# A change to a kernel

A Trainium2 kernel in raw Bass. Each change is traced through the code before it is run; then its result is given, and at the end why.

## The inputs

From the reference program:

~~~python
kernel_name = 'mk_adj_resnorm_d4_adj_r2_2a14a9'
~~~

The reference program's inputs, by name, type and shape:

~~~text
x: float32 [16, 512, 64]
adj: float32 [16, 512, 512]
nodemask: bool [16, 512]
L0_gnn_W1: float32 [64, 128]
L0_gnn_b1: float32 [128]
L0_gnn_W2: float32 [128, 64]
L0_gnn_b2: float32 [64]
L1_gnn_kernel: float32 [64, 64]
L2_gnn_gamma: float32 [64]
L2_gnn_beta: float32 [64]
L2_gnn_W: float32 [64, 64]
L2_gnn_b: float32 [64]
L3_gnn_W1: float32 [64, 64]
L3_gnn_b1: float32 [64]
L3_gnn_W2: float32 [64, 64]
L3_gnn_b2: float32 [64]
L3_gnn_W_ih: float32 [192, 64]
L3_gnn_b_ih: float32 [192]
L3_gnn_W_hh: float32 [192, 64]
L3_gnn_b_hh: float32 [192]
~~~

## The kernel

This version passes the check below. Parts that the changes do not touch are left out, as marked.

~~~python
from contextlib import ExitStack
import concourse.bass as bass
from concourse import mybir
ALU = mybir.AluOpType
ACT = mybir.ActivationFunctionType
DT = mybir.dt
F32, F16, BF16, U16, I16, I32, U8 = DT.float32, DT.float16, DT.bfloat16, DT.uint16, DT.int16, DT.int32, DT.uint8
B, N, C, H = 16, 512, 64, 128
P = 128
NT = N // P
PAIRS = B // 2
G = 16
# ... lines 13 to 15 left out
K = 6
# ... lines 17 to 21 left out
GROUPS = C // 8
STEEP = 64.0
MASKS = 2 * NT - 1
DEEP = 4
UNITS = K * GROUPS
PER_TILE = UNITS // NT
TURNS = K + K // 2
# ... lines 29 to 53 left out
def hold(eng, sem, value, passed):
    eng.wait_ge(sem, value)
    eng.sem_inc(passed, 1)
def half(g, h):
    return [(q, g * SLOTS + q, g) for q in range(h * SLOTS // 2, (h + 1) * SLOTS // 2)]
def build(nc, x_in, adj_in, mask_in, w0a, b0a, w0b, b0b, k1, gamma, beta, w2, b2,
          w3a, b3a, w3b, b3b, w_ih, b_ih, w_hh, b_hh, out):
    ctx = ExitStack()
    with ctx:
        def sb(name, shape, dt):
            return ctx.enter_context(nc.sbuf_tensor(name, shape, dt))
        def sem(name):
            return ctx.enter_context(nc.semaphore(name))
        parts_d = nc.dram_tensor("parts_d", [3, B, C, N], BF16, kind="Internal").ap()
        adjt_d = nc.dram_tensor("adjt_d", [B, P, NT, N], BF16, kind="Internal").ap()
# ... lines 69 to 79 stand in the diff
        k1_s = sb("k1_s", [C, C], F32)
        rank_t = sb("rank_t", [P, NT, B, C], F16)
# ... lines 82 to 90 left out
        with ExitStack() as bank_ctx:
            ring = [bank_ctx.enter_context(nc.psum_tensor(f"ring{i}", [P, 512], F32)) for i in range(2)]
# ... lines 93 to 100 stand in the diff
            def ss(name, shape, dt):
                return sort_ctx.enter_context(nc.sbuf_tensor(name, shape, dt))
# ... lines 103 to 120 left out
        def sb(name, shape, dt):
            return first_ctx.enter_context(nc.sbuf_tensor(name, shape, dt))
        eye = sb("eye", [P, NT, N], BF16)
        upper = sb("upper", [P, N], BF16)
        group_end = sb("group_end", [P, G, C], F16)
# ... lines 126 to 132 stand in the diff
        iota_m = sb("iota_m", [P, 2], I32)
# ... lines 134 to 143 stand in the diff
        adj_l = sb("adj_l", [P, NT, N], BF16)
        neigh_t = sb("neigh_t", [P, NT, N], BF16)
# ... lines 146 to 148 left out
        small_u = sb("small_u", [P, 4, NT], U16)
        mult3 = sb("mult3", [P, NT, 3], U16)
        low3 = sb("low3", [P, NT, 3], U16)
        frac3 = sb("frac3", [P, NT, 3], U16)
# ... lines 153 to 176 stand in the diff
        stats = sb("stats", [P, NT, 6], F32)
        moments = sb("moments", [P, NT, 2], F32)
        inv = sb("inv", [P, 2, NT], F32)
        first_ctx.close()
        sb = outer
# ... lines 182 to 204 left out
        last_dev = sb("last_dev", [P, B, NT], F32)
        names = """x_loaded w_loaded const cdone xT_ps xT_ev step_done stay_done swap_ready swap_used parts_ready
# ... lines 207 to 213 stand in the diff
            gate_ps rz_ready cand_ready new_ready graph_done last_var last_dev_ready tile_done""".split()
        S = {n: sem(n) for n in names}
        adjs_in = [sem(f"adjs_in{q}") for q in range(SLOTS)]
        block = ctx.enter_context(nc.Block())
        flat = "p a b -> p (a b)"
        def xb(b):
            return x_all[:, :, b, :]
        @block.sync
# ... lines 222 to 228 stand in the diff
                             (b3a_s[:, :], b3a.rearrange("(c o) -> c o", o=1)), (w3b_s[0:C, :], w3b),
                             (w3b_s[C:C + 1, :], b3b.rearrange("(o c) -> o c", o=1)),
# ... lines 231 to 234 left out
                sp.dma_start(dst, src).then_inc(S["w_loaded"], 16)
            for s in range(3):
                sp.wait_ge(S["parts_ready"], s + 1)
                for h in range(2):
                    sp.dma_start(parts_d[s].rearrange("(a h) c n -> h c a n", h=2)[h], parts[C * h:C * h + C, s]).then_inc(S["parts_out"], 16)
            def load_adj(b):
                sp.dma_start(adj_f[:, :, :], adj_in[b].rearrange("(t p) n -> p t n", p=P)).then_inc(S["adj_loaded"], 16)
            sp.wait_ge(S["parts_out"], 96)
            load_adj(0)
            def body(b, look):
                if look is not None:
# ... lines 246 to 248 left out
                    for q in range(4):
                        for s in range(3):
                            sp.dma_start(table[32 * q:32 * q + 32, s, :, 16 * q:16 * q + 16],
                                         parts_d[s, look].rearrange("(g q) (a e) -> q a g e", q=4, e=16)[q]).then_inc(S["table_in"], 16)
                    hold(sp, S["adj_out"], 16 * look + 16, S["sp_passed"])
                    sp.dma_start(adj_l[:, :, :], adjt_d[look]).then_inc(S["adjl_in"], 16)
                if b is not None:
# ... lines 256 to 262 stand in the diff
            body(1, 0)
            with sp.Fori(2, B - 1) as b:
# ... lines 265 to 267 left out
            sp.wait_ge(S["l1_done"], 1)
            with sp.Fori(0, B // SLOTS) as g0:
                b0 = g0 * SLOTS
                for q in range(SLOTS):
                    b = b0 + q
                    hold(sp, S["graph_done"], b + 1, S["sp_passed"])
                    sp.dma_start(adj_s[q][:, :, :], adjt_d[b]).then_inc(adjs_in[q], 16)
            for t in range(NT):
                sp.wait_ge(S["tile_done"], t + 1)
                sp.dma_start(out.rearrange("b (t p) c -> t p b c", p=P)[t], x_all[:, t]).then_inc(S["out_done"], 16)
            sp.wait_ge(S["out_done"], 64)
        @block.gpsimd
        def _(g):
            n = [0]
            def made(ins):
                ins.then_inc(S["const"], 1)
                n[0] += 1
            def here():
                g.wait_ge(S["const"], n[0])
            made(g.memset(ident[:, :], 0.0))
            made(g.iota(place[:, :], [[1, N]], base=0, channel_multiplier=0, allow_small_or_imprecise_dtypes=True))
            made(g.memset(ones_row[:, :], 1.0))
            here()
            made(g.affine_select(out=ident[:, :], in_=ident[:, :], compare_op=ALU.not_equal, fill=1.0, base=0,
# ... lines 292 to 297 stand in the diff
            g.drain().then_inc(S["cdone"], 1)
            g.wait_ge(S["parts_out"], 96)
# ... lines 300 to 308 stand in the diff
            made(g.memset(below[:, :, :, (G - 1) * C:], 1.0))
            made(g.memset(one_u[:, :], 1.0))
            made(g.iota(group_end[:, :, :], [[SPAN, G], [0, C]], base=SPAN, channel_multiplier=0, allow_small_or_imprecise_dtypes=True))
            made(g.iota(half_id[:, :, :, :], [[1, 2], [2, G], [0, C]], base=0, channel_multiplier=0, allow_small_or_imprecise_dtypes=True))
            made(g.iota(group_tag[:, :, :], [[1024, G], [0, C]], base=0, channel_multiplier=0, allow_small_or_imprecise_dtypes=True))
# ... lines 314 to 327 left out
            made(g.affine_select(out=sel_a2, in_=sel_a2, compare_op=ALU.is_ge, fill=0.0, base=31,
                                 pattern=[[-1, C * 32]], channel_multiplier=32))
            made(g.affine_select(out=sel_a[:, :], in_=sel_a[:, :], compare_op=ALU.is_ge, fill=0.0, base=31 - C * 32,
                                 pattern=[[-1, C * 32]], channel_multiplier=32))
            made(g.affine_select(out=sel_b[:, :], in_=sel_b[:, :], compare_op=ALU.is_ge, fill=0.0, base=15,
                                 pattern=[[-1, P * 16]], channel_multiplier=16))
            made(g.affine_select(out=sum16[:, :], in_=sum16[:, :], compare_op=ALU.is_ge, fill=0.0, base=15,
# ... lines 335 to 340 stand in the diff
            g.drain().then_inc(S["cdone"], 1)
        @block.tensor
        def _(pe):
            mm, tp = nc.tensor.matmul, nc.tensor.transpose
# ... lines 345 to 363 left out
            def turn_adj(b):
                for j in range(NT):
                    for i in range(NT):
                        if j == 0:
                            pe.wait_ge(S["adjb_ready"], NT * b + i + 1)
# ... lines 369 to 372 left out
            def graph(b, l):
                pe.wait_ge(S["neighT_ready"], b + 1)
                for i in range(NT):
                    for j in range(NT):
                        ins = mm(nb_sum[:, i:i + 1], neigh_t[:, j, P * i:P * i + P], ones_b[:, :], start=(j == 0), stop=(j == NT - 1))
# ... lines 378 to 383 stand in the diff
                        ins = mm(ring[i % 2][:, P * j:N], neigh_t[:, j, P * i:P * i + P], upper[:, 0:N - P * j], start=(j == 0), stop=(j == NT - 1))
                    ins.then_inc(S["cnt_ps"], 1)
                    if l is not None and i in (1, 2):
# ... lines 387 to 410 left out
            def spread(l, u):
                k, g8 = divmod(u, GROUPS)
                at, row = 32 * 8 * g8, (k % 2) * C + 8 * g8
                if u:
                    pe.wait_ge(S["near_ready"], UNITS * l + u)
                mm(bcast[:, 2, :], sel_b[:, 16 * row:16 * row + P], idx_bt[:, k // 2, :], start=True, stop=True).then_inc(S["place_ps"], 1)
                if u:
                    pe.wait_ge(S["hot_ready"], UNITS * l + u)
                mm(bcast[:, 0, :], sel_a[:, at:at + P], idx_t[:, k, :], start=True, stop=True)
                mm(bcast[:, 1, :], sel_a[:, at + P:at + 2 * P], idx_t[:, k, :], start=True, stop=True).then_inc(S["bc_ps"], 1)
            def lookup(l, u):
                k, g8 = divmod(u, GROUPS)
                if u == 0:
                    pe.wait_ge(S["table_in"], 192 * l + 192)
                pe.wait_ge(S["hot_ready"], UNITS * l + u + 1)
                if u >= 2:
                    pe.wait_ge(S["prod_ready"], UNITS * l + u - 1)
                for h in range(2):
                    for s in range(3):
# ... lines 430 to 449 stand in the diff
                    ins = mm(ring[0][:, C * i:C * i + C], ones_row[:, :], b0b_s[:, :], start=False, stop=True)
                ins.then_inc(S["y_ps"], 1)
                hold(pe, S["x1_ready"], l + 1, S["pe_passed"])
                for i in range(NT):
                    ins = tp(ring[1][0:C, P * i:P * i + P], pre[:, i, :], ident[:, :])
                ins.then_inc(S["fx_ps"], 1)
                pe.wait_ge(S["fx_ev"], 2 * l + 2)
# ... lines 457 to 461 left out
                for i in range(NT):
                    for j in range(NT):
                        for s in range(3):
                            ins = mm(ring[1][:, C * i:C * i + C], adj_l[:, j, P * i:P * i + P], split3[:, s, j, :],
                                     start=(j == 0 and s == 0), stop=(j == NT - 1 and s == 2))
                    ins.then_inc(S["g_ps"], 1)
            def body(b, l, more=True):
# ... lines 469 to 485 stand in the diff
                    lookup(l, 0)
# ... lines 487 to 495 stand in the diff
                        if b is not None and i + 1 < NT and q % 2 == 1:
                            chunk(b, i + 1, q // 2)
                        if l is not None:
# ... lines 499 to 508 stand in the diff
                        pe.wait_ge(S["cw_ev"], NT * CW * b + NT * CW)
                    dense(l)
                if b is not None:
                    if more:
                        turn_adj(b + 1)
                    pe.wait_ge(S["idx_ready"], b + 1)
                    if more:
                        pe.wait_ge(S["adjT_ev"], NT * b + 2 * NT)
                    for u in range(TURNS):
# ... lines 518 to 525 stand in the diff
            body(0, None)
            with pe.Fori(1, B - 1) as b:
                body(b, b - 1)
            body(B - 1, B - 2, more=False)
# ... lines 530 to 542 left out
            mm(bank[2][C:C + 1, 0, 0:C], bn_s[:, 3:4], w2_s[:, :], start=True, stop=True).then_inc(S["b2f_ps"], 1)
# ... lines 544 to 548 left out
            def stage(new, old):
# ... lines 550 to 552 left out
                for q, b, g in old:
                    hold(pe, S["ht_ev"], b + 1, S["pe_passed"])
                    mm(bank[q][0:C, 0, :], w3a_s[:, :], cur_t[q][0:C, :], start=True, stop=True).then_inc(S["m1_ps"], 1)
# ... lines 556 to 583 left out
                for q, b, g in old:
                    pe.wait_ge(S["msg_ev"], b + 1)
                    for i in range(NT):
                        dst = bank[q][:, i // 2, 256 * (i % 2):256 * (i % 2) + 256]
# ... lines 588 to 598 left out
        def _(act):
            run = nc.scalar.activation
            for t in range(1, NT, 2):
                act.dma_start(x_all[:, t], x_in.rearrange("b (t p) c -> t p b c", p=P)[t]).then_inc(S["x_loaded"], 16)
# ... lines 603 to 609 stand in the diff
            stays = 0
            for n, (p, r, d, m, at) in enumerate(steps):
                if r:
                    act.wait_ge(S["step_done"], n)
                    wait(act, S["stay_done"], stays)
                    for src, dst in zip(staying(keys[n % 2], p, d), staying(keys[1 - n % 2], p, d)):
# ... lines 616 to 619 left out
            for e, (p, r, d, m, at) in enumerate(reversed(steps)):
                if e >= 2:
                    act.wait_ge(S["swap_used"], e - 1)
                run(swap[:, e % 2, 0:PAIRS * m * p], swapped[:, at:at + PAIRS * m * p], ACT.Copy).then_inc(S["swap_ready"], 1)
            for a in range(PAIRS):
                act.wait_ge(S["rankT_ps"], a + 1)
                run(rank_t[:, :, 2 * a:2 * a + 2, :].rearrange("p t b c -> p t (b c)"),
                    ring[a % 2][:, :].rearrange("p (t q) -> p t q", t=NT), ACT.Copy).then_inc(S["rankT_ev"], 1)
            def convert(b):
# ... lines 629 to 633 left out
                for i in range(NT):
                    run(adj_b[:, i, :], adj_f[:, i, :], ACT.Copy, accum_out=rowsum[:, b, i:i + 1]).then_inc(S["adjb_ready"], 1)
                if not (isinstance(b, int) and b == 0):
                    act.wait_ge(S["adj_out"], 16 * b)
                for j in range(NT):
                    act.wait_ge(S["adjT_ps"], NT * b + j + 1)
                    run(adj_t[:, j, :], bcast[:, j % 2, :].bitcast(BF16)[:, 0:N], ACT.Copy).then_inc(S["adjT_ev"], 1)
            def chunk(b, i, n):
# ... lines 642 to 648 left out
                dst = cnt2[:, i % 2, 512 * n:512 * n + 512] if n < 2 else words[:, n // 2, 512 * (n % 2):512 * (n % 2) + 512]
                run(dst, ring[u % 2][:, :], ACT.Copy).then_inc(S["cw_ev"], 1)
            def mask(b, i, h, k):
                if k == 0:
                    act.wait_ge(S["limit_ready"], b + 1)
                    act.wait_ge(S["cw_ev"], NT * CW * b + CW * i + 2)
                    wait(act, S["mask_used"], 2 * (NT * b + i - 1) + h + 1)
# ... lines 656 to 660 left out
            def spread(l, u):
                act.wait_ge(S["place_ps"], UNITS * l + u + 1)
                if u >= DEEP:
                    act.wait_ge(S["prod_ready"], UNITS * l + u - DEEP + 1)
                run(near[:, u % DEEP], bcast[:, 2, :], ACT.Copy).then_inc(S["near_ready"], 1)
                act.wait_ge(S["bc_ps"], UNITS * l + u + 1)
# ... lines 667 to 673 stand in the diff
                run(inv[:, 0, :], small[:, 14, :], ACT.Sqrt).then_inc(S["sd_ready"], 1)
                act.wait_ge(S["z_ready"], 3 * l + 2)
                run(inv[:, 1, :], small[:, 13, :], ACT.Sqrt).then_inc(S["sd_ready"], 1)
                act.wait_ge(S["fx_ps"], 2 * l + 2)
                run(feat_t[:, :], ring[1][0:C, :], ACT.Copy).then_inc(S["fx_ev"], 1)
                act.wait_ge(S["z_ready"], 3 * l + 3)
# ... lines 680 to 685 stand in the diff
                    for n in range(CW):
                        chunk(b, 0, n)
                        if n == 1 and l is not None:
                            spread(l, 2)
                elif l is not None:
# ... lines 691 to 705 left out
                if l is not None:
                    dense(l)
                if b is not None:
                    if more:
# ... lines 710 to 716 stand in the diff
                body(b, b - 1)
            body(B - 1, B - 2, more=False)
            body(None, B - 1)
            act.wait_ge(S["wT_ps"], 1)
            run(wih_s[0:C, :], bank[0][0:C, 0, 0:3 * C], ACT.Copy).then_inc(S["w23_ready"], 1)
            run(whh_s[0:C, :], bank[0][0:C, 0, 3 * C:6 * C], ACT.Copy).then_inc(S["w23_ready"], 1)
            run(root[:, :, :], rowsum[:, :, :], ACT.Sqrt).then_inc(S["roots2"], 1)
            act.wait_ge(S["bn_var"], 1)
            run(bn_s[:, 1:2], bn_s[:, 0:1], ACT.Sqrt).then_inc(S["bn_dev"], 1)
            def stage(new, old):
                for q, b, g in old:
                    act.wait_ge(S["ht_ps"], b + 1)
                    run(cur_t[q][0:C, :], bank[q][0:C, 1, :], ACT.Copy).then_inc(S["ht_ev"], 1)
                for q, b, g in old:
                    act.wait_ge(S["m1_ps"], b + 1)
                    run(mid_t[q][0:C, :], bank[q][0:C, 0, :], ACT.Relu, bias=b3a_s[:, :]).then_inc(S["m1_ev"], 1)
                for q, b, g in new:
                    act.wait_ge(S["xt_ps"], b + 1)
                    run(cur_t[q][0:C, :], bank[q][0:C, 0, :], ACT.Copy).then_inc(S["xt_ev"], 1)
                for q, b, g in old:
                    act.wait_ge(S["msg_ps"], b + 1)
                    run(msg_t[q][0:C, :], bank[q][0:C, 0, :], ACT.Relu).then_inc(S["msg_ev"], 1)
                for q, b, g in new:
                    act.wait_ge(S["var_ready"], b + 1)
                    run(dev[q][:, 1, :], dev[q][:, 0, :], ACT.Sqrt).then_inc(S["dev_ready"], 1)
                for q, b, g in old:
                    act.wait_ge(S["gate_ps"], b + 1)
                    run(gate[q][:, :, :], bank[q][:, :, :].rearrange("p k (i n) -> p (k i) n", i=2)[:, :, 0:2 * C], ACT.Sigmoid).then_inc(S["rz_ready"], 1)
                for q, b, g in old:
                    act.wait_ge(S["cand_ready"], b + 1)
                    run(cand[q][:, :, :], scl[q][:, :, :], ACT.Tanh).then_inc(S["new_ready"], 1)
# ... lines 748 to 754 left out
            run(last_dev[:, :, :], last_mom[:, 1], ACT.Sqrt).then_inc(S["last_dev_ready"], 1)
        @block.vector
        def _(dve):
            v = nc.vector
            tt, ts, stt = v.tensor_tensor, v.tensor_scalar, v.scalar_tensor_tensor
            count = [0]
            def did(ins):
                ins.then_inc(S["dve_chain"], 1)
                count[0] += 1
                return count[0]
# ... lines 765 to 767 left out
            def then(ins):
                need(did(ins))
            def restart():
                need(count[0])
                dve.sem_clear(S["dve_chain"])
                count[0] = 0
            def tell(name):
                need(count[0])
                v.engine_nop().then_inc(S[name], 1)
# ... lines 777 to 800 left out
            for e, (p, r, d, m, at) in enumerate(reversed(steps)):
# ... lines 802 to 806 left out
                tt(de, de, sw, ALU.mult).then_inc(S["swap_used"], 1)
# ... lines 808 to 812 left out
            tell("rank_ready")
# ... lines 814 to 816 left out
            did(v.tensor_copy(iota_a[:, :], iota_m[:, 0:1]))
# ... lines 818 to 824 stand in the diff
            def rank_bits(b):
# ... lines 826 to 831 left out
            def members(b, j):
# ... lines 833 to 841 left out
                tt(halves, halves, rank_u[:, 1, j].unsqueeze(1).to_broadcast([P, 2 * G, C]), ALU.mult).then_inc(S["member_ready"], 1)
            nb, en, f1, f2, s1, s2 = (small[:, n, :] for n in range(6))
            def graph(b):
                members(b, 0)
                dve.wait_ge(S["adjb_ready"], NT * b + NT)
# ... lines 847 to 849 left out
                tell("neighT_ready")
                members(b, 1)
                members(b, 2)
# ... lines 853 to 858 stand in the diff
                then(ts(f2, small_u[:, 1, :], 2.0, 1.0, ALU.mult, ALU.add))
                did(tt(f1, f1, en, ALU.mult))
                then(tt(f2, f2, en, ALU.mult))
                did(ts(s1, f1, -1.0, None, ALU.add))
                then(ts(s2, f2, -1.0, None, ALU.add))
                for i in range(NT):
# ... lines 865 to 869 left out
                    tt(drop1[:, i, :], drop1[:, i, :], drop2[:, :], ALU.add).then_inc(S["drop_ready"], 1)
                members(b, 3)
                for j in range(NT):
                    dve.wait_ge(S["rs_ps"], NT * b + j + 1)
                    then(stt(out=kept_t[:, j, :], in0=ring[j % 2][:, :], scalar=0.0, in1=neigh_t[:, j, :], op0=ALU.is_equal, op1=ALU.mult))
                    tt(kept_t[:, j, P * j:P * j + P], kept_t[:, j, P * j:P * j + P], eye[:, j, P * j:P * j + P], ALU.add).then_inc(S["kept_ready"], 1)
                dve.wait_ge(S["nv_ps"], b + 1)
                for t in range(3):
                    did(ts(mult3[:, :, t], nv_sum, float(t + 1), -float(t + 1), ALU.mult, ALU.add))
# ... lines 879 to 885 stand in the diff
                for t in range(3):
                    did(ts(weight[:, :, t, 1], frac3[:, :, t], QW[t] / 4, None, ALU.mult))
                need(count[0])
                for t in range(3):
                    did(ts(weight[:, :, t, 0], weight[:, :, t, 1], -1.0, QW[t], ALU.mult, ALU.add))
# ... lines 891 to 916 stand in the diff
                    for q in range(PER_TILE):
                        unit(l, u + q)
                    return
                cnt = cnt2[:, i % 2]
# ... lines 921 to 930 left out
                for h in range(2):
# ... lines 932 to 935 left out
                    if h == 0:
                        dve.wait_ge(S["cw_ev"], NT * CW * b + CW * i + CW)
                        did(tt(change[:, :, 0:last], words[:, :, 0:last], words[:, :, C:], ALU.bitwise_xor))
                        v.tensor_copy(change[:, :, last:], words[:, :, 0:C]).then_inc(S["tile_read"], 1)
# ... lines 940 to 943 left out
                    for w in range(3):
# ... lines 945 to 947 left out
                        else:
                            ins.then_inc(S["mask_used"], 1)
                        if w + 1 >= early:
                            unit(l, at + w + 1)
                    dve.wait_ge(S["mask_used"], 2 * (NT * b + i) + h + 1)
                    a = picked[:, :, :, :].rearrange("p w k n -> p (w k) n")
                    n = G * C // 2
                    while n > C:
                        then(tt(a[:, :, 0:n], a[:, :, 0:n], a[:, :, n:2 * n], ALU.bitwise_xor))
                        if n >= G * C // 4:
                            unit(l, at + (4 if n == G * C // 2 else 5))
                        n //= 2
                    did(tt(result[:, :, i, 3 * h:3 * h + 3, :], picked[:, :, :, 0:C], picked[:, :, :, C:2 * C], ALU.bitwise_xor))
            big = NT * K * C
            def r3(n):
                return result[:, n].rearrange("p t k c -> p (t k c)")
            pool9 = picked[:, :, :, :].rearrange("p w k n -> p (w k n)")
            more = change[:, :, :].rearrange(flat)
            tmp = [pool9[:, big * n:big * n + big] for n in range(6)] + [more[:, big * n:big * n + big] for n in range(2)] + [words[:, 0:2, :].rearrange(flat)[:, 0:big]]
            def pop(word, x2, x4, x8, t):
                then(ts(t, word, 1, 0x5555, ALU.logical_shift_right, ALU.bitwise_and))
                then(tt(x2, word, t, ALU.subtract))
                did(ts(t, x2, 2, 0x3333, ALU.logical_shift_right, ALU.bitwise_and))
                then(ts(x4, x2, 0x3333, None, ALU.bitwise_and))
                then(tt(x4, x4, t, ALU.add))
                then(ts(t, x4, 4, None, ALU.logical_shift_right))
                then(tt(t, t, x4, ALU.add))
                then(ts(x8, t, 0x0F0F, None, ALU.bitwise_and))
            cx, wl, wh = r3(0), r3(1), r3(2)
            x2, x4, x8, t, r, bit, sh, blk, t2 = tmp
# ... lines 978 to 982 left out
            def bits_first():
# ... lines 984 to 993 left out
                then(ts(t.bitcast(I16), bit, -1.0, None, ALU.mult))
                q3 = "p (q c) -> p q c"
                x16 = idx[:, :, :, 0, :].rearrange("p t k c -> p (t k) c")
# ... lines 997 to 1003 stand in the diff
                did(tt(t, t, bit, ALU.mult))
                then(ts(sh, bit, 3, None, ALU.logical_shift_left))
# ... lines 1006 to 1019 left out
            def norm_a():
# ... lines 1021 to 1026 left out
                then(ts(small[:, 14, :], moments[:, :, 1], EPS, None, ALU.add))
                tell("z_ready")
            def norm_b():
                then(v.reciprocal(inv[:, 0, :], inv[:, 0, :]))
# ... lines 1031 to 1041 stand in the diff
                    did(stt(out=pre[:, i, :], in0=ring[0][:, C * i:C * i + C], scalar=mask_t[:, i, bass.ds(l, 1)], in1=x_all[:, i, l, :], op0=ALU.mult, op1=ALU.add))
                need(count[0])
# ... lines 1044 to 1077 left out
            def body(b, l):
                if b is not None:
                    graph(b)
                for i in range(NT):
                    select(b, i, l)
# ... lines 1083 to 1090 stand in the diff
                    ffn_end(l)
                if b is not None:
                    pop(wl, x2, x4, x8, t)
                if l is not None:
# ... lines 1095 to 1099 left out
                if b is not None:
                    bits_third()
                    tell("idx_ready")
                if l is not None:
                    gcn_end(l)
                restart()
# ... lines 1106 to 1113 stand in the diff
                    did(v.memset(t[q][C:C + 1, :], 1.0))
            tell("l1_done")
# ... lines 1116 to 1153 left out
            def stage(new, old, done):
# ... lines 1155 to 1169 left out
                for q, b, g in new:
# ... lines 1171 to 1177 left out
                    ts(dev[q][:, 0, :], mom[q][:, :, 1], EPS, None, ALU.add).then_inc(S["var_ready"], 1)
                for q, b, g in new:
                    then(tt(cur[q][:, :, :], cur[q][:, :, :], spread_of(mom[q][:, :, 0]), ALU.subtract))
                for q, b, g in new:
                    dve.wait_ge(S["dev_ready"], b + 1)
                    then(v.reciprocal(dev[q][:, 1, :], dev[q][:, 1, :]))
                    tt(cur[q][:, :, :], cur[q][:, :, :], spread_of(dev[q][:, 1, :]), ALU.mult).then_inc(S["x3_ready"], 1)
                for q, b, g in old:
# ... lines 1186 to 1189 left out
                    tt(scl[q][:, :, :], pieces[:, :, 2 * C:3 * C], scl[q][:, :, :], ALU.add).then_inc(S["cand_ready"], 1)
# ... lines 1191 to 1237 left out
~~~

## The check

Each version is built for the chip and then run in the instruction-level simulator with its race detector on. The run must end, and the outputs must be finite and agree with the reference within bounds. A version can fail by a data race, a semaphore race, a deadlock, NaN or inf, wrong values, a read of memory that it has not written, or a refusal by the build. The simulator fills memory that was never written with NaN and refuses most reads of bytes that still belong to an earlier tile.

## Change 1, to the kernel above

~~~diff
--- before.py
+++ after.py
@@ -69,11 +69,12 @@
         x_all = sb("x_all", [P, NT, B, C], F32)
         ident = sb("ident", [P, P], F32)
         identb = sb("identb", [P, P], BF16)
+        identh = sb("identh", [P, P], F16)
         rowsum = sb("rowsum", [P, B, NT], F32)
         mask_t = sb("mask_t", [P, NT, B], F32)
         stage_w = sb("stage_w", [P, 5, C], F32)
         ones_row = sb("ones_row", [1, P], F32)
-        w0a_s = sb("w0a_s", [C, H], F32)
+        w0a_s = sb("w0a_s", [2 * C, H], F32)
         b0a_s = sb("b0a_s", [H, 1], F32)
         w0b_s = sb("w0b_s", [H, C], F32)
         b0b_s = sb("b0b_s", [1, C], F32)
@@ -93,8 +94,7 @@
             bcast = bank_ctx.enter_context(nc.psum_tensor("bcast", [P, 3, 512], F32))
             rows = [bank_ctx.enter_context(nc.psum_tensor(f"rows{i}", [P, 512], F32)) for i in range(2)]
             found_bank = bank_ctx.enter_context(nc.psum_tensor("found_bank", [P, 512], F32))
-        found = found_bank[:, 0:NT * C].rearrange("p (t c) -> p t c", t=NT)
-        nb_sum, nv_sum = (found_bank[:, NT * C + NT * n:NT * C + NT * n + NT] for n in range(2))
+        nb_sum = nv_sum = ring[1][:, 0:NT]
         bank = [ctx.enter_context(nc.psum_tensor(f"bank{i}", [P, 2, 512], F32)) for i in range(SLOTS)]
         sort_ctx = ExitStack()
         with sort_ctx:
@@ -126,7 +126,7 @@
         half_id = sb("half_id", [P, 2, G, C], F16)
         group_tag = sb("group_tag", [P, G, C], U16)
         one_u = sb("one_u", [P, C], U16)
-        sel_a = sb("sel_a", [P, C * 32], BF16)
+        sel_a = sb("sel_a", [P, C * 32], F16)
         eq_bias = sb("eq_bias", [P, 1], F32)
         sel_b = sb("sel_b", [P, P * 16], BF16)
         iota_p = sb("iota_p", [P, 1], I32)
@@ -134,10 +134,13 @@
         iota_a = sb("iota_a", [P, 1], F32)
         iota_b = sb("iota_b", [P, 1], F32)
         sum16 = sb("sum16", [P, 8], F32)
+        sum_to = sb("sum_to", [P, GROUPS, C], F32)
         ones_b = sb("ones_b", [P, 1], BF16)
         below = sb("below", [P, 2, 3, G * C], BF16)
         table = sb("table", [P, 3, 2 * GROUPS, C], BF16)
-        adj_f = sb("adj_f", [P, NT, N], F32)
+        late = sb("late", [P, 4, G * C], U16)
+        change = late[:, 0:3, :]
+        adj_f = late[:, :, :].rearrange("p a n -> p (a n)").bitcast(F32).rearrange("p (t n) -> p t n", t=NT)
         adj_b = sb("adj_b", [P, NT, N], BF16)
         neigh = sb("neigh", [P, NT, N], BF16)
         adj_t = sb("adj_t", [P, NT, N], BF16)
@@ -153,24 +156,23 @@
         limit = sb("limit", [P, NT, 3, 2], F32)
         edge = sb("edge", [P, NT, 3, 2], F32)
         weight = sb("weight", [P, NT, 3, 2], F32)
-        weight_old = sb("weight_old", [P, NT, 3, 2], F32)
         member = sb("member", [P, NT, 3, G * C], BF16)
         rank_u = sb("rank_u", [P, 2, NT, C], U16)
         half_of = sb("half_of", [P, NT, C], F16)
         cnt2 = sb("cnt2", [P, 2, G * C], F16)
         words = sb("words", [P, 3, G * C], U16)
-        change = sb("change", [P, 3, G * C], U16)
         picked = sb("picked", [P, 3, 3, G * C], U16)
         result = sb("result", [P, 3, NT, K, C], U16)
-        idx = sb("idx", [P, NT, K, 2, C], BF16)
+        idx = sb("idx", [P, NT, K, 2, C], F16)
         idx_b = sb("idx_b", [P, NT, K * C], BF16)
-        idx_t = sb("idx_t", [P, K, N], BF16)
+        idx_t = sb("idx_t", [P, K, N], F16)
         idx_bt = sb("idx_bt", [P, 3, N], BF16)
         near = sb("near", [P, DEEP, N], BF16)
         hot = sb("hot", [P, DEEP, 2, N], BF16)
-        prod = sb("prod", [P, 3, N], F32)
+        prod = sb("prod", [P, DEEP, N], F32)
+        x_now = sb("x_now", [P, NT, C], F32)
         agg = sb("agg", [P, NT, C], F32)
-        hid_t, feat_t = prod[:, 0, :], prod[0:C, 1, :]
+        hid_t, sum_t, feat_t = prod[:, 0, :], prod[:, 1, :], prod[0:C, 1, :]
         pre = sb("pre", [P, NT, C], F32)
         scaled = sb("scaled", [P, NT, C], F32)
         split3 = near[:, 0:2, :].rearrange("p a n -> p (a n)")[:, 0:3 * NT * C].rearrange("p (s t c) -> p s t c", s=3, t=NT)
@@ -207,7 +209,7 @@
             parts_out rank_ready rankT_ps rankT_ev mask_ready mT_ps adj_loaded adjb_ready adjT_ps adjT_ev adj_out
             neighT_ready nb_ps cnt_ps drop_ready rs_ps kept_ready nv_ps nv_read member_ready cw_ps cw_ev
             tile_read limit_ready mask_made mask_used idx_ready idxT_ps idxT_ev table_in adjl_in bc_ps place_ps
-            near_ready hot_ready row_ps prod_ready found_ps acc_done ffn_x fx_ps fx_ev h_ps h_ev y_ps z_ready
+            near_ready hot_ready row_ps prod_ready found_ps x_copied nb_read fx_ps fx_ev h_ps h_ev y_ps z_ready
             sd_ready x1_ready tr_ps split_ready g_ps dve_chain out_done sp_passed pe_passed w23_ready wT_ps
             l1_done bT_ps bn_read bn_var bn_dev bn_shift b2f_ps w2f_ready roots2 cur_ready xt_ps xt_ev lin_ps
             cut_ready agg_ps var_ready dev_ready x3_ready ht_ps ht_ev m1_ps m1_ev m2_ps cut2_ready msg_ps msg_ev
@@ -222,7 +224,7 @@
         def _(sp):
             for t in range(0, NT, 2):
                 sp.dma_start(x_all[:, t], x_in.rearrange("b (t p) c -> t p b c", p=P)[t]).then_inc(S["x_loaded"], 16)
-            for dst, src in ((w0a_s[:, :], w0a), (b0a_s[:, :], b0a.rearrange("(h o) -> h o", o=1)), (w0b_s[:, :], w0b),
+            for dst, src in ((w0a_s[0:C, :], w0a), (w0a_s[C:2 * C, :], w0a), (b0a_s[:, :], b0a.rearrange("(h o) -> h o", o=1)), (w0b_s[:, :], w0b),
                              (b0b_s[:, :], b0b.rearrange("(o c) -> o c", o=1)), (k1_s[:, :], k1), (mask_u[:, :], mask_in),
                              (gamma_s[:, :], gamma.rearrange("(c o) -> c o", o=1)), (beta_s[:, :], beta.rearrange("(c o) -> c o", o=1)),
                              (w2_s[:, :], w2), (b2_s[C:C + 1, :], b2.rearrange("(o c) -> o c", o=1)), (w3a_s[:, :], w3a),
@@ -256,7 +258,7 @@
                     hold(sp, S["adjT_ev"], NT * b + NT, S["sp_passed"])
                     sp.dma_start(adjt_d[b], adj_t[:, :, :]).then_inc(S["adj_out"], 16)
                     if not (isinstance(b, int) and b == B - 1):
-                        hold(sp, S["adjb_ready"], NT * b + NT, S["sp_passed"])
+                        hold(sp, S["mask_used"], 2 * NT * b + 2 * NT, S["sp_passed"])
                         load_adj(b + 1)
             body(0, None)
             sp.wait_ge(S["cdone"], 2)
@@ -292,6 +294,7 @@
                                  pattern=[[-1, P]], channel_multiplier=1))
             here()
             made(g.tensor_copy(identb[:, :], ident[:, :]))
+            made(g.tensor_copy(identh[:, :], ident[:, :]))
             for a in range(PAIRS):
                 made(g.tensor_copy(perm[:, a, :], place[:, :]))
             here()
@@ -300,9 +303,10 @@
             made(g.memset(eye[:, :, :], 0.0))
             made(g.iota(iota_p[:, :], [[1, 1]], base=0, channel_multiplier=1))
             made(g.memset(upper[:, :], 1.0))
-            sel_a2 = table[:, 0:2, :, :].rearrange("p s g c -> p (s g c)")
-            made(g.iota(sel_a2, [[0, C], [2, 32]], base=-32, channel_multiplier=0, allow_small_or_imprecise_dtypes=True))
-            made(g.memset(sel_a[:, :], -1.0))
+            sel_a2 = table[:, 0:2, :, :].bitcast(F16).rearrange("p s g c -> p (s g c)")
+            made(g.iota(sel_a2, [[0, C], [1, 32]], base=-16, channel_multiplier=0, allow_small_or_imprecise_dtypes=True))
+            made(g.memset(sel_a[:, :], 1.0))
+            made(g.memset(sum_to[:, :, :], 0.0))
             made(g.memset(sel_b[:, :], 1.0))
             made(g.memset(sum16[:, :], 1.0))
             made(g.memset(ones_b[:, :], 1.0))
@@ -335,6 +339,8 @@
                                  pattern=[[16, 8]], channel_multiplier=-1))
             here()
             made(g.tensor_tensor(sel_a[:, :], sel_a[:, :], sel_a2, ALU.add))
+            for g8 in range(GROUPS):
+                made(g.tensor_copy(sum_to[:, g8, 8 * g8:8 * g8 + 8], sum16[:, :]))
             here()
             made(g.memset(table[:, :, :, :], 0.0))
             here()
@@ -378,6 +384,8 @@
                 ins.then_inc(S["nb_ps"], 1)
                 for i in range(NT):
                     pe.wait_ge(S["adjT_ev"], NT * b + NT)
+                    if i == 1:
+                        pe.wait_ge(S["nb_read"], b + 1)
                     if i >= 2:
                         pe.wait_ge(S["drop_ready"], NT * b + i - 1)
                     for j in range(NT):
@@ -430,20 +438,17 @@
                         ins = mm(rows[u % 2][C * h:C * h + C, :], table[:, s, 2 * g8 + h, :], hot[:, u % DEEP, h, :], start=(s == 0), stop=(s == 2))
                 ins.then_inc(S["row_ps"], 1)
             def total(l, u):
-                k, g8 = divmod(u, GROUPS)
-                if g8 == 0 and k >= 1:
-                    pe.wait_ge(S["acc_done"], K * l + k)
+                g8, h = u % GROUPS, u % 2
                 pe.wait_ge(S["prod_ready"], UNITS * l + u + 1)
-                for i in range(NT):
-                    ins = mm(found[:, i, 8 * g8:8 * g8 + 8], prod[:, u % 3, P * i:P * i + P], sum16[:, :], start=True, stop=True)
-                ins.then_inc(S["found_ps"], 1)
+                mm(found_bank[C * h:C * h + C, :], sum_to[:, g8, :], prod[:, u % DEEP, :], start=(u < 2), stop=(u == UNITS - 1),
+                   skip_group_check=True).then_inc(S["found_ps"], 1)
             def dense(l):
-                hold(pe, S["ffn_x"], l + 1, S["pe_passed"])
-                for i in range(NT):
-                    ins = tp(ring[0][0:C, P * i:P * i + P], scaled[:, i, :], ident[:, :])
+                hold(pe, S["x_copied"], l + 1, S["pe_passed"])
+                for i in range(NT):
+                    ins = mm(found_bank[0:C, P * i:P * i + P], x_now[:, i, :], ident[:, :], start=False, stop=(i == NT - 1), skip_group_check=True)
                 ins.then_inc(S["fx_ps"], 1)
                 pe.wait_ge(S["fx_ev"], 2 * l + 1)
-                mm(ring[1][:, :], w0a_s[:, :], feat_t[:, :], start=True, stop=True).then_inc(S["h_ps"], 1)
+                mm(ring[1][:, :], w0a_s[:, :], sum_t[:, :], start=True, stop=True).then_inc(S["h_ps"], 1)
                 pe.wait_ge(S["h_ev"], l + 1)
                 for i in range(NT):
                     mm(ring[0][:, C * i:C * i + C], hid_t[:, P * i:P * i + P], w0b_s[:, :], start=True, stop=False)
@@ -469,17 +474,19 @@
                 if b is not None:
                     graph(b, l)
                     for n in range(CW):
+                        if n == 1:
+                            pe.wait_ge(S["nv_read"], b + 1)
                         chunk(b, 0, n)
                         if n == 1:
-                            pe.wait_ge(S["nv_read"], b + 1)
                             if l is not None:
                                 spread(l, 2)
                         if n == 3 and l is not None:
                             lookup(l, 2)
-                            total(l, 0)
                     if l is not None:
                         spread(l, 3)
                         lookup(l, 3)
+                        total(l, 0)
+                        total(l, 1)
                 elif l is not None:
                     spread(l, 0)
                     spread(l, 1)
@@ -487,9 +494,10 @@
                     lookup(l, 1)
                     spread(l, 2)
                     lookup(l, 2)
-                    total(l, 0)
                     spread(l, 3)
                     lookup(l, 3)
+                    total(l, 0)
+                    total(l, 1)
                 for i in range(NT):
                     for q in range(PER_TILE):
                         u = PER_TILE * i + q
@@ -499,10 +507,11 @@
                             if u > 1 and u + 2 < UNITS:
                                 spread(l, u + 2)
                             if u >= 4:
-                                total(l, u - 3)
                                 lookup(l, u)
+                                if u % 2:
+                                    total(l, u - 3)
+                                    total(l, u - 2)
                 if l is not None:
-                    total(l, UNITS - 3)
                     total(l, UNITS - 2)
                     total(l, UNITS - 1)
                     if b is not None:
@@ -518,8 +527,10 @@
                         if u >= 2:
                             pe.wait_ge(S["idxT_ev"], TURNS * b + u - 1)
                         for i in range(NT):
-                            src = idx[:, i, u, :, :].rearrange(flat) if u < K else idx_b[:, i, P * (u - K):P * (u - K) + P]
-                            ins = tp(bcast[:, u % 2, :].bitcast(BF16)[:, P * i:P * i + P], src, identb[:, :])
+                            if u < K:
+                                ins = tp(bcast[:, u % 2, :].bitcast(F16)[:, P * i:P * i + P], idx[:, i, u, :, :].rearrange(flat), identh[:, :])
+                            else:
+                                ins = tp(bcast[:, u % 2, :].bitcast(BF16)[:, P * i:P * i + P], idx_b[:, i, P * (u - K):P * (u - K) + P], identb[:, :])
                         ins.then_inc(S["idxT_ps"], 1)
                     pe.wait_ge(S["idxT_ev"], TURNS * b + TURNS)
             turn_adj(0)
@@ -603,7 +614,7 @@
             for a in range(PAIRS):
                 act.wait_ge(S["xT_ps"], a + 1)
                 run(keys[0][:, a, :], ring[a % 2][:, :], ACT.Copy).then_inc(S["xT_ev"], 1)
-            act.wait_ge(S["w_loaded"], 16 * 18)
+            act.wait_ge(S["w_loaded"], 16 * 19)
             run(mask_f[:, :], mask_u[:, :], ACT.Copy).then_inc(S["mask_ready"], 1)
             act.wait_ge(S["mT_ps"], 1)
             run(mask_t[:, :, :].rearrange(flat), bcast[:, 0, 0:NT * B], ACT.Copy).then_inc(S["mask_ready"], 1)
@@ -667,7 +678,7 @@
                 run(hot[:, u % DEEP].rearrange(flat), bcast[:, 0:2, :].rearrange(flat), ACT.Relu, bias=eq_bias[:, :]).then_inc(S["hot_ready"], 1)
             def dense(l):
                 act.wait_ge(S["fx_ps"], 2 * l + 1)
-                run(feat_t[:, :], ring[0][0:C, :], ACT.Copy).then_inc(S["fx_ev"], 1)
+                run(sum_t[:, :], found_bank[:, :], ACT.Copy).then_inc(S["fx_ev"], 1)
                 act.wait_ge(S["h_ps"], l + 1)
                 run(hid_t[:, :], ring[1][:, :], ACT.Relu, bias=b0a_s[:, :]).then_inc(S["h_ev"], 1)
                 act.wait_ge(S["z_ready"], 3 * l + 1)
@@ -680,6 +691,7 @@
                 run(inv[:, 0, :], small[:, 14, :], ACT.Sqrt).then_inc(S["sd_ready"], 1)
             def body(b, l, more=True):
                 if l is not None:
+                    run(x_now[:, :, :], xb(l), ACT.Copy).then_inc(S["x_copied"], 1)
                     spread(l, 0)
                     spread(l, 1)
                 if b is not None:
@@ -710,7 +722,7 @@
                         convert(b + 1)
                     for u in range(TURNS):
                         act.wait_ge(S["idxT_ps"], TURNS * b + u + 1)
-                        run(idx_t[:, u, :] if u < K else idx_bt[:, u - K, :], bcast[:, u % 2, :].bitcast(BF16)[:, 0:N], ACT.Copy).then_inc(S["idxT_ev"], 1)
+                        run(idx_t[:, u, :] if u < K else idx_bt[:, u - K, :], bcast[:, u % 2, :].bitcast(F16 if u < K else BF16)[:, 0:N], ACT.Copy).then_inc(S["idxT_ev"], 1)
             convert(0)
             body(0, None)
             with act.Fori(1, B - 1) as b:
@@ -818,7 +830,7 @@
             then(v.tensor_copy(iota_b[:, :], iota_m[:, 1:2]))
             then(ts(iota_a[:, :], iota_a[:, :], -16.0, None, ALU.add))
             then(tt(iota_a[:, :], iota_a[:, :], iota_a[:, :], ALU.mult))
-            then(ts(eq_bias[:, :], iota_a[:, :], -1.0, 1.0, ALU.mult, ALU.add))
+            then(ts(eq_bias[:, :], iota_a[:, :], -0.5, None, ALU.mult))
             dve.wait_ge(S["mask_ready"], 2)
             dve.wait_ge(S["rankT_ev"], PAIRS)
             restart()
@@ -853,6 +865,7 @@
                 dve.wait_ge(S["nb_ps"], b + 1)
                 did(ts(en, nb_sum, float(TRIM), None, ALU.is_gt))
                 then(ts(small_u[:, 0, :], nb_sum, 1.0, None, ALU.add))
+                tell("nb_read")
                 did(tt(en, en, mask_t[:, :, b], ALU.mult))
                 then(ts(small_u[:, 1, :], small_u[:, 0, :], 1, None, ALU.logical_shift_right))
                 did(ts(f1, small_u[:, 1, :], 1.0, None, ALU.add))
@@ -879,7 +892,6 @@
                 tell("nv_read")
                 did(ts(low3[:, :, :], mult3[:, :, :], 2, None, ALU.logical_shift_right))
                 then(ts(frac3[:, :, :], mult3[:, :, :], 3, None, ALU.bitwise_and))
-                did(v.tensor_copy(weight_old[:, :, :, :], weight[:, :, :, :]) if not (isinstance(b, int) and b == 0) else v.memset(weight_old[:, :, :, :], 0.0))
                 did(ts(limit[:, :, :, 0], low3[:, :, :], 0.0, None, ALU.add))
                 then(ts(limit[:, :, :, 1], low3[:, :, :], 1.0, None, ALU.add))
                 ts(edge[:, :, :, :], limit[:, :, :, :], 0.5, STEEP, ALU.add, ALU.mult).then_inc(S["limit_ready"], 1)
@@ -891,26 +903,13 @@
                 need(count[0])
             def value(l, u):
                 dve.wait_ge(S["row_ps"], UNITS * l + u + 1)
-                if u >= 3:
-                    dve.wait_ge(S["found_ps"], UNITS * l + u - 2)
-                stt(out=prod[:, u % 3, :], in0=near[:, u % DEEP, :], scalar=iota_b[:, :], in1=rows[u % 2][:, :], op0=ALU.is_equal, op1=ALU.mult).then_inc(S["prod_ready"], 1)
-            def add_up(l, k):
-                dve.wait_ge(S["found_ps"], UNITS * l + GROUPS * (k + 1))
-                if k:
-                    dve.wait_ge(S["acc_done"], K * l + k)
-                for i in range(NT):
-                    w = weight_old[:, i, k // 2, k % 2:k % 2 + 1]
-                    if k == 0:
-                        ins = ts(agg[:, i, :], found[:, i, :], w, None, ALU.mult)
-                    else:
-                        ins = stt(out=agg[:, i, :], in0=found[:, i, :], scalar=w, in1=agg[:, i, :], op0=ALU.mult, op1=ALU.add)
-                ins.then_inc(S["acc_done"], 1)
+                if u >= DEEP:
+                    dve.wait_ge(S["found_ps"], UNITS * l + u - DEEP + 1)
+                stt(out=prod[:, u % DEEP, :], in0=near[:, u % DEEP, :], scalar=iota_b[:, :], in1=rows[u % 2][:, :], op0=ALU.is_equal, op1=ALU.mult).then_inc(S["prod_ready"], 1)
             def unit(l, u):
                 if l is None:
                     return
                 value(l, u)
-                if u % GROUPS == 1 and u > GROUPS:
-                    add_up(l, u // GROUPS - 1)
             def select(b, i, l):
                 u = PER_TILE * i
                 if b is None:
@@ -997,7 +996,10 @@
                 did(stt(out=x16, in0=blk.rearrange(q3, c=C), scalar=-16.0, in1=bit.rearrange(q3, c=C), op0=ALU.add, op1=ALU.add))
                 then(tt(t, t, wh, ALU.bitwise_and))
                 then(tt(wl, wl, t, ALU.bitwise_xor))
-                did(tt(idx[:, :, :, 1, :].rearrange("p t k c -> p (t k) c"), x16, x16, ALU.mult))
+                squared = t2.bitcast(F16).rearrange(q3, c=C)
+                then(tt(squared, x16, x16, ALU.mult))
+                did(stt(out=idx[:, :, :, 1, :].rearrange("p t k c -> p (t k) c"), in0=squared, scalar=-0.5,
+                        in1=weight[:, :, :, :].rearrange("p i t s -> p (i t s)").unsqueeze(2).to_broadcast([P, NT * K, C]), op0=ALU.mult, op1=ALU.add))
             def bits_second():
                 then(ts(t, x8, 255, None, ALU.bitwise_and))
                 then(tt(bit, r, t, ALU.is_ge))
@@ -1031,11 +1033,6 @@
                 for i in range(NT):
                     did(ts(pre[:, i, :], pre[:, i, :], moments[:, i, 0:1], inv[:, 0, i:i + 1], ALU.subtract, ALU.mult))
                 need(count[0])
-            def ffn_start(l):
-                add_up(l, K - 1)
-                dve.wait_ge(S["acc_done"], K * l + K)
-                then(tt(scaled[:, :, :], xb(l), agg[:, :, :], ALU.add))
-                tell("ffn_x")
             def ffn_end(l):
                 dve.wait_ge(S["y_ps"], l + 1)
                 for i in range(NT):
@@ -1083,8 +1080,6 @@
                 need(count[0]) if count[0] else None
                 if b is not None:
                     bits_start()
-                if l is not None:
-                    ffn_start(l)
                 if b is not None:
                     bits_first()
                 if l is not None:
@@ -1106,8 +1101,6 @@
             body(0, None)
             with dve.Fori(1, B) as b:
                 body(b, b - 1)
-            dve.wait_ge(S["idxT_ev"], TURNS * B)
-            then(v.tensor_copy(weight_old[:, :, :, :], weight[:, :, :, :]))
             body(None, B - 1)
             for q in range(SLOTS):
                 for t in (cur_t, mid_t, msg_t):
~~~

### Trace

1. Hunks in order.
- Allocation: `identh` F16; `w0a_s` grows to 2C rows. `found` goes, and `nb_sum = nv_sum = ring[1][:, 0:NT]`.
- `sel_a`, `idx`, `idx_t` become F16; `sum_to` [P, 8, 64] F32 is new.
- `late` [P, 4, 1024] U16 is new; `change = late[:, 0:3, :]`, and `adj_f` is an F32 view of all of `late`.
- `weight_old` goes; `prod` gets DEEP slots; `x_now` and `sum_t = prod[:, 1, :]` are new.
- Semaphores: `acc_done` and `ffn_x` go, `x_copied` and `nb_read` come.
- SP: a second `w0a` load; `load_adj(b + 1)` now waits on `mask_used` instead of `adjb_ready`.
- GpSimd: `identh`, the new `sel_a` coefficients, `sum_to`.
- PE: `nb_read` and `nv_read` waits; `total` accumulates in `found_bank`; `dense` adds x by matmul; idx transposes in F16.
- ACT: `w_loaded` at 19, `sum_t` copy, `x_now` copy, F16 view of the bank.
- DVE: bias, `nb_read`, `value`, no `add_up` or `ffn_start`, weight folded into `idx`, `squared` in `t2`.

2. Weight count. The list gains exactly one DMA, `(w0a_s[C:2 * C, :], w0a)`, and the wait moves from `16 * 18` to `16 * 19`. These agree.

3. `total`: u=0 writes `found_bank[0:64]` with start, and u=1 writes `found_bank[64:128]` with start. The Trainium skill's PSUM page limits the clearing to the bank times the written quadrants, so the second start leaves quadrants 0 and 1 alone. u=2 uses g8=2, h=0, start False. Its stationary has zeros outside columns 16..23, so it adds zero elsewhere. u=47 is g8=7, h=1. Odd g8 channels sit in the upper half and even ones in the lower; both rows of `w0a_s` hold the same weights, so the halves are summed in the h matmul. `dense` adds x to 0:C with start False, onto set bits. The algebra holds.

4. Could the totals stall? Units 0 and 1 are totalled before the loop. At u=5 units 2 and 3 follow, at u=47 units 44 and 45, then 46 and 47: 48 increments of `found_ps`. `value(4)` needs `found_ps` 1, and `value(6)` needs 3, given by `total(l, 2)` at u=5. `lookup(l, u)` needs `prod_ready` u-1, thus `value(u-2)`, thus `found_ps` u-5, available two units earlier. No cycle appears here.

5. `prod` slot 1 doubles as `sum_t`. ACT writes it after `fx_ps` 2l+1, which PE issues after `total(l, 47)`, so slot 1's last reader (unit 45) is done. The next `value(l+1, 1)` waits on `row_ps`, which PE issues after the h matmul. Ordered.

6. `x_now`: ACT writes it at the start of its body; the previous reader finished before `fx_ps` 2(l-1)+1, which ACT itself waited for. PE reads after `x_copied` l+1. Ordered.

7. Weight in the one-hot. `idx` slot 1 becomes w - x²/2 with x in -16..15; with `sel_a` and `eq_bias` the sum is w - d²/2, so relu isolates d=0 when 0 ≤ w ≤ 0.5. The flattening `(i t s)` matches `(t k)` with k=2t+s. F16 near 128 steps by 1/16, so exactness depends on `QW`. `QW` is defined in lines left out; not decided here.

8. `nb_sum` and `nv_sum` share ring[1]. `tell("nb_read")` follows both reads, and PE waits on it before i=1 rewrites ring[1]. `nv_read` now stands before `chunk(b, 0, 1)`. Which ring each chunk uses is left out.

9. `late`. Its size is 4·1024·2 = 8192 bytes per partition, and `adj_f` is 4·512·4 = 8192. `change` covers bytes 0..6143, thus rows t=0..2 of `adj_f`. Who uses `change`, and until when? First user: `select`, through the xor and masking. The last masking of tile 3, h=1 carries `ins.then_inc(S["mask_used"], 1)`, bringing the value to 8b+8. SP waits `2 * NT * b + 2 * NT` = 8b+8. That use is covered.

10. Second user: `more = change[:, :, :].rearrange(flat)`, and `tmp` takes two pieces of it, `more[:, big * n:big * n + big] for n in range(2)`. big = 4·6·64 = 1536, so the two pieces fill the 3072 elements exactly. In `x2, x4, x8, t, r, bit, sh, blk, t2 = tmp`, entries 0 to 5 are `picked`, entries 6 and 7 (`sh`, `blk`) are `change`, and 8 is `words`. So `sh` and `blk` are now bytes of `adj_f`.

11. When are they used? DVE `body(b, l)` runs all four `select` calls, then `bits_start()`, `bits_first()` and later parts. The printed parts hold `in0=blk.rearrange(q3, c=C)` in `bits_first` and `then(ts(sh, bit, 3, None, ALU.logical_shift_left))` in `bits_second`. All this comes after `mask_used` reached 8b+8; even the picked reduction of the last tile stands between.

12. Does SP wait for that? For b=0: `hold(sp, S["adjT_ev"], NT * b + NT, ...)`, the store of `adj_t`, `hold(sp, S["mask_used"], 8, ...)`, `load_adj(1)`. `load_adj` is a bare `dma_start` with no wait. No wait on `idx_ready` or a later DVE event lies between. The DMA on trip 0 writes `late` rows while DVE still writes and reads `blk` and `sh`. A middle trip b=7 waits for 64, with the same gap; trip b=15 loads nothing.

13. Could DVE be held until the load has landed instead? Even then, DVE's writes to `sh` would have to be ordered with ACT's `convert(b + 1)`, which reads `adj_f`. In batch 0 ACT starts that convert before waiting on `idxT_ps`, with no printed DVE event for the bits work between. The old code had `adj_f` and `change` as separate tensors, so the scratch use was harmless there. The overlap is therefore new.

14. `squared` uses `t2`, in `words`, outside `late`. Whether `t2` is live there depends on lines left out.

15. Forecast: the unordered accesses of step 12 occur in batch 0, before any output exists. The DMA write of `adj_f` and the DVE accesses of `blk` and `sh` touch the same SBUF bytes with nothing between them. Damaged indices would be a consequence, but the race detector should meet the access pair first. Accumulation and totals look sound.

Verdict before the run: it fails with a data race (chance of passing: 5 in 100).

### Result

The version failed with a data race.

~~~text
RaceCondition: Single-core race (core 0)
WRITE(late) without proper synchronization with prior op READ(late) which is Activation instruction #192, but this WRITE is only synchronized with Activation instructions through #190.
Prior Instruction I-5191 : ACT Activation out=[dt.bfloat16@adj_b_set+512:[[2048, 128], [1, 512]], dt.float32@rowsum_set+5:[[64, 128], [1, 1]]] in=[dt.float32@late_set+512:[[2048, 128], [1, 512]], 0, 1, 0] func=ActivationFunctionType.Copy  update:S[adjb_ready]++1
Current Instruction I-7537 : DVE TensorScalarPtr wait:S[dve_chain]>=127 out=[dt.uint16@late_set+1536:[[4096, 128], [1, 1536]]] in=[dt.uint16@result_set:[[4608, 128], [1, 1536]], 10, 1] op0=AluOpType.logical_shift_right reverse0=False op1=AluOpType.logical_shift_left reverse1=False apply_transpose=False is_tensor_scalar_addr=False is_scalar_tensor_tensor=False is_tensor_tensor_scan=False negate_second_output=False  update:S[dve_chain]++1
~~~

## Trying a fix

Step 12 found it, with step 13's reader: I-5191 is `convert(1)`, tile 1 (`rowsum_set+5`), and I-7537 writes `blk` at `late_set+1536` in batch 0. `load_adj(b + 1)` must wait for the last scratch use; `idx_ready`, told after `bits_third()`, supplies that for load and convert.

~~~diff
--- before.py
+++ after.py
@@ -259,5 +259,5 @@
                     sp.dma_start(adjt_d[b], adj_t[:, :, :]).then_inc(S["adj_out"], 16)
                     if not (isinstance(b, int) and b == B - 1):
-                        hold(sp, S["mask_used"], 2 * NT * b + 2 * NT, S["sp_passed"])
+                        hold(sp, S["idx_ready"], b + 1, S["sp_passed"])
                         load_adj(b + 1)
             body(0, None)
~~~

`tell` waits for the counted DVE work, so load and convert follow all use of `sh` and `blk`. The number of holds stays the same. The new risk is a cycle: PE and ACT wait for the next adjacency before the index transposes, but only after `dense(l)`, and DVE tells `idx_ready` before `gcn_end(l)`, so none appears. Left-out scratch lines, `t2` and the F16 exactness could still hide a second fault; passing is the likelier end. Chance of passing: 80 in 100.

The patched version passed the check.

The run confirms that `load_adj(b + 1)` behind `idx_ready` removes the race and brings no deadlock in the simulator; the patched version was not run on a chip. The patch cures the fault and keeps the shared `late`. It gives up the overlap of the next adjacency load with the bit work of the current batch, and in batch 0 that of the convert too. The no-cycle argument leaned partly on left-out lines of the DVE body.

## Why change 1 failed

The deciding rule comes from the Trainium skill's overview: the engines run in parallel, and only semaphores order them. Before the change, `adj_f` and `change` were separate tensors, which protected the scratch. A chip could be harmed too, since nothing stopped DVE from overwriting adjacency before ACT read it (not run).

The trace in hindsight. The decisive steps are 9 to 13: they place `sh` and `blk` in `change`, and `change` in `adj_f`, beyond the reach of the `mask_used` wait. Step 13 names the reported conflict, though by `sh`; the message's write is `blk`.

Step 15 expects "The DMA write of `adj_f` and the DVE accesses" as the pair met first. The reported pair is ACT's read of `adj_f` and DVE's write of `blk`. The DMA pair had no printed ordering either, and the patched version orders both through the one wait.

Recounting finds 8b+8, the 1536-element pieces, 48 totals and the one added weight load right. Steps 7, 8 and 14 leaned on left-out lines (`QW`, the chunk rings, `t2`). The patched version keeps the weight folding, the shared ring and `squared` in `t2`, so these doubts close for the simulator only.

To carry over. When two tensors are merged into one allocation, list every alias of each, later scratch views included, and check that each write to the shared bytes is ordered, one way or the other, with every other access of them, not just with the main use.
